# A change to a kernel

A Trainium2 kernel in raw Bass. Each change is traced through the code before it is run; then its result is given, and at the end why.

## The inputs

From the reference program:

~~~python
kernel_name = 'mk_adj_seq_d1_adj_r2_32b762'
~~~

The reference program's inputs, by name, type and shape:

~~~text
x: float32 [32, 256, 256]
adj: bool [32, 256, 256]
L0_gnn_ln1_g: float32 [256]
L0_gnn_ln1_b: float32 [256]
L0_gnn_ln2_g: float32 [256]
L0_gnn_ln2_b: float32 [256]
L0_gnn_Wq: float32 [256, 256]
L0_gnn_bq: float32 [256]
L0_gnn_Wk: float32 [256, 256]
L0_gnn_bk: float32 [256]
L0_gnn_Wv: float32 [256, 256]
L0_gnn_bv: float32 [256]
L0_gnn_Wo: float32 [256, 256]
L0_gnn_bo: float32 [256]
L0_gnn_W1: float32 [256, 1024]
L0_gnn_b1: float32 [1024]
L0_gnn_W2: float32 [1024, 256]
L0_gnn_b2: float32 [256]
~~~

## The kernel

This version passes the check below. Parts that the changes do not touch are left out, as marked.

~~~python
from contextlib import ExitStack
import concourse.bass as bass
from concourse import mybir
ALU = mybir.AluOpType
ACT = mybir.ActivationFunctionType
AX = mybir.AxisListType
F32 = mybir.dt.float32
F32R = mybir.dt.float32r
U8 = mybir.dt.uint8
P = 128
HEADS = 8
# ... lines 12 to 24 stand in the diff
        self.groups = groups
        self.looped = (3, groups - 1)
    def has(self, j, back):
        return not isinstance(j, int) or 0 <= j - back < self.groups
    def units(self, j):
        def there(name):
            if name.startswith("W2"):
                return self.has(j, 2)
# ... lines 33 to 41 stand in the diff
            return sum(self.bank(n) == bank for n in self.units(k))
        def before(k):
            return sum(in_iteration(i) for i in range(k))
        first = self.looped[0]
        units = self.units(j - back if isinstance(j, int) else first)
# ... lines 47 to 51 left out
def wait(engine, semaphore, count):
    if isinstance(count, int) and count <= 0:
        return
    engine.wait_ge(semaphore, count)
def copied(step, by_act):
    return sum((s in COPIED_BY_ACT) == by_act for s in range(step + 1))
def gnn_block(nc, x, adj, columns, bo_row, b2_row, wq, wk, wv, wo, w1, w2, out):
    B, S, H = x.shape
    FF = w1.shape[1]
    HD = H // HEADS
    KC = H // P
    FC = FF // P
    GB = 2
    G = B // GB
    QT = S // P
    TOK = GB * S
    TILES = TOK // P
    QUADS = GB * KC
# ... lines 70 to 76 stand in the diff
    with ExitStack() as ctx:
        def sb(name, shape, dt=F32):
            return ctx.enter_context(nc.sbuf_tensor(name, shape, dt))
        def psum(name):
# ... lines 81 to 83 left out
        split = {}
# ... lines 85 to 87 left out
        cols = sb("cols", [P, columns.shape[1]])
        qk_bias = sb("qk_bias", [P, 4])
        bv_col = sb("bv_col", [P, KC])
        b1_col = sb("b1_col", [P, FC])
        bo_all = sb("bo_all", [P, H])
        b2_all = sb("b2_all", [P, H])
# ... lines 94 to 105 stand in the diff
        neg_max = sb("neg_max", [P, STEPS, QT])
        row_sum = sb("row_sum", [P, STEPS, QT])
        row_inv = sb("row_inv", [P, 4, QT])
        inv_wide = sb("inv_wide", [P, QT, 4, HD])
        probs = sb("probs", [P, 4, QT, S])
        probs_t = sb("probs_t", [P, 8, 512])
        inv_t = sb("inv_t", [P, 2, S])
# ... lines 113 to 118 stand in the diff
        hidden = sb("hidden", [P, 2, TOK])
        hid_hi = sb("hid_hi", [P, FC, TOK], F32R)
        hid_lo = sb("hid_lo", [P, FC, TOK], F32R)
        stats1 = sb("stats1", [P, TILES, 6])
        stats2 = sb("stats2", [P, TILES, 6])
# ... lines 124 to 129 left out
        raw = {
# ... lines 131 to 137 left out
        G1, BE1, G2, BE2, BQ, BK, BV, B1 = 0, 2, 4, 6, 8, 10, 12, 14
        score_bank = [psum(f"score_bank{i}") for i in range(2)]
        pt_bank = [psum(f"pt_bank{i}") for i in range(2)]
# ... lines 141 to 146 left out
        bias_mm, biases_ready, bv_ready, bv_spread = (
            sem("bias_mm"), sem("biases_ready"), sem("bv_ready"), sem("bv_spread"))
        hi_by_dve, hi_by_act, weights_split = sem("hi_by_dve"), sem("hi_by_act"), sem("weights_split")
# ... lines 150 to 155 left out
        norm1_hi_ready, norm2_hi_ready = sem("norm1_hi_ready"), sem("norm2_hi_ready")
        proj_hi_ready = sem("proj_hi_ready")
        stacked = [sem(f"stacked{c}") for c in range(KC)]
        mask_ready = sem("mask_ready")
# ... lines 160 to 164 left out
        x_biased, result_seeded = sem("x_biased"), sem("result_seeded")
        hid_hi_ready, hid_lo_ready = sem("hid_hi_ready"), sem("hid_lo_ready")
        stored = sem("stored")
        filled = [sem(f"filled{i}") for i in range(DENSE_BANKS)]
        read = [sem(f"read{i}") for i in range(DENSE_BANKS)]
        def run(engine, body, first=0):
            lo, hi = plan.looped
# ... lines 172 to 177 left out
        def carried(engine):
            engine.sem_inc(passed, 1)
        def wait_filled(engine, j, unit, back=0):
            wait(engine, filled[plan.bank(unit)], plan.uses(j, unit, back))
        def wait_free(engine, j, unit):
            wait(engine, read[plan.bank(unit)], plan.uses(j, unit) - 1)
        def wait_read(engine, j, unit, back=0):
            wait(engine, read[plan.bank(unit)], plan.uses(j, unit, back))
        def bank_of(unit):
            return dense[plan.bank(unit)]
        block = ctx.enter_context(nc.Block())
        @block.sync
        def _(sp):
            sp.dma_start(cols[:], columns).then_inc(consts_in, 16)
            sp.dma_start(bo_all[:], bo_row.partition_broadcast(P)).then_inc(consts_in, 16)
            sp.dma_start(b2_all[:], b2_row.partition_broadcast(P)).then_inc(consts_in, 16)
            sp.dma_start(norm1[:], x_dram[:, 0:TILES]).then_inc(x_ln1_in, 16)
            for name, w in (("wq", wq), ("wk", wk), ("wv", wv), ("wo", wo), ("w1", w1), ("w2", w2)):
                sp.dma_start(raw[name], w.rearrange("(c p) n -> p c n", p=P)).then_inc(w_in[name], 16)
# ... lines 197 to 202 stand in the diff
                if plan.has(j, 0):
                    wait(sp, mask_ready, j)
                    carried(sp)
                    sp.dma_start(adj_u8[:], adj_dram[:, bass.ds(j * TILES, TILES)]).then_inc(adj_in, 16)
                if plan.has(j, 2):
                    for u in range(GB):
                        wait_read(sp, j, f"W2_{u}")
                        carried(sp)
                        sp.dma_start(out_dram[:, bass.ds((j - 2) * TILES + QT * u, QT)],
                                     result[:, QT * u:QT * u + QT]).then_inc(stored, 16)
                if plan.has(j, -1):
                    wait_filled(sp, j, "LN1T1")
                    carried(sp)
                    sp.dma_start(norm1[:], x_dram[:, bass.ds((j + 1) * TILES, TILES)]).then_inc(x_ln1_in, 16)
                if plan.has(j, 0):
# ... lines 218 to 234 stand in the diff
        def _(pe):
            def beta_products(bank, names, beta):
                column = 0
                for name in names:
                    pe.wait_ge(w_in[name], 16)
                    for m in range(split[name][0].shape[2] // P):
                        for k in range(KC):
                            last = pe.matmul(bank[:, column:column + 1], raw[name][:, k, P * m:P * m + P],
                                             cols[:, beta + k:beta + k + 1], start=(k == 0), stop=(k == KC - 1))
                        column += 1
                last.then_inc(bias_mm, 1)
# ... lines 246 to 248 left out
            def three(bank, lhs, rhs, chunks, release=None):
                n = 0
                for c in range(chunks):
                    for a, b in ((0, 0), (0, 1), (1, 0)):
                        last = pe.matmul(bank, lhs(a, c), rhs(b, c), start=(n == 0), stop=(n == 3 * chunks - 1))
# ... lines 254 to 271 stand in the diff
                wait(pe, probs_ready, 2 * (STEPS * a + t + 1))
                before, turns = (t - 2, a) if t >= 2 else (t - 2 + STEPS, a - 1)
                if before in COPIED_BY_ACT:
                    wait(pe, pt_by_act, turns * copied(STEPS - 1, True) + copied(before, True))
                else:
                    wait(pe, pt_by_dve, turns * copied(STEPS - 1, False) + copied(before, False))
                for k in range(QT):
                    for q in range(QT):
                        last = pe.transpose(pt_bank[t % 2][:, S * k + P * q:S * k + P * q + P],
                                            probs[:, t % 4, q, P * k:P * k + P], ident[:])
                last.then_inc(pt_filled, 1)
            def values(j, quad):
# ... lines 284 to 291 left out
                for k in range(QT):
                    for g in range(4):
                        h = 4 * c + g
                        last = pe.matmul(pv_bank[HD * g:HD * g + HD, S * (quad % 2):S * (quad % 2) + S],
# ... lines 296 to 298 left out
                last.then_inc(pv_done, 1)
            def turn_inverse(j, quad):
                unit = f"RT{quad}"
                wait(pe, wide_ready, QUADS * (j - 1) + quad + 1)
                wait_free(pe, j, unit)
                for q in range(QT):
# ... lines 305 to 324 stand in the diff
                source, ready, group = (norm1, norm1_ready, j) if which == 1 else (norm2, norm2_ready, j - 1)
                wait_free(pe, j, unit)
                for t in range(TILES):
                    if k == 0:
                        wait(pe, ready, TILES * group + t + 1)
                    last = pe.transpose(bank_of(unit)[:, P * t:P * t + P], source[:, t, P * k:P * k + P], ident[:])
                last.then_inc(filled[plan.bank(unit)], 1)
            def project(j, m):
                unit, w = f"QK{m}", split["wk" if m % 2 else "wq"]
                if m == 0:
                    wait_read(pe, j, "LN1T0")
# ... lines 336 to 349 stand in the diff
                done = QUADS * (j - 1) + KC * (b + 1)
                wait(pe, attn_hi_ready, done)
                wait(pe, attn_lo_ready, done)
                wait_free(pe, j, unit)
                for t in range(QT):
                    tile = QT * b + t
                    three(bank_of(unit)[:, H * t:H * t + H], lambda a, k: att[a][:, k, P * tile:P * tile + P],
                          lambda c, k: split["wo"][c][:, k, :], KC, filled[plan.bank(unit)] if t == QT - 1 else None)
            def mlp_in(j, f):
                unit, w = f"W1_{f}", split["w1"]
                if f == 0:
# ... lines 361 to 420 stand in the diff
        def _(act):
            for name in ("wo", "w2"):
                act.wait_ge(w_in[name], 16)
                nc.scalar.copy(split[name][0][:], raw[name]).then_inc(hi_by_act, 1)
            def exps(j, t):
                a = j - 1
                for q in range(QT):
                    wait(act, max_ready, 2 * (STEPS * a + t) + q + 1)
# ... lines 429 to 431 left out
            def copy_turned(j, t):
                if t not in COPIED_BY_ACT:
                    return
                a = j - 1
                wait(act, pt_filled, STEPS * a + t + 1)
                wait(act, pv_done, QUADS * a + t // 4 - 1)
                nc.scalar.copy(probs_t[:, t % 8, :], pt_bank[t % 2][:]).then_inc(pt_by_act, 1)
            def copy_inverse(j, quad):
                unit = f"RT{quad}"
                wait_filled(act, j, unit)
                wait(act, attn_ready, QUADS * (j - 1) + quad - 1)
# ... lines 443 to 467 stand in the diff
                unit = f"V{b}"
                wait_filled(act, j, unit)
                wait(act, pv_done, QUADS * j)
                nc.scalar.copy(v_nat[:, b].rearrange("p t h -> p (t h)"),
                               bank_of(unit)[:]).then_inc(read[plan.bank(unit)], 1)
            def gelu(j, f):
                unit = f"W1_{f}"
                wait_filled(act, j, unit)
                wait(act, hid_hi_ready, FC * (j - 1) + f - 1)
                wait(act, hid_lo_ready, FC * (j - 1) + f - 1)
                nc.scalar.activation(hidden[:, f % 2, :], bank_of(unit)[:], ACT.Gelu, bias=b1_col[:, f:f + 1],
                                     scale=1.0).then_inc(read[plan.bank(unit)], 1)
            def body(j):
# ... lines 481 to 515 stand in the diff
        @block.vector
        def _(dve):
            def split_weight(number, name, gain=None):
                hi, lo = split[name]
                dve.wait_ge(w_in[name], 16)
                if gain is None:
                    dve.wait_ge(hi_by_act, {"wo": 1, "w2": 2}[name])
                    nc.vector.tensor_tensor(lo[:], raw[name], hi[:].bitcast(F32), ALU.subtract).then_inc(weights_split, 1)
# ... lines 524 to 527 left out
                for k in range(KC):
                    dve.wait_ge(hi_by_dve, KC * number + k + 1)
                    last = nc.vector.scalar_tensor_tensor(
# ... lines 531 to 533 left out
            def row_statistics(source, stats, step, moments, ready, first, count, group):
                for t in range(first, first + count):
                    nc.vector.bn_stats(stats[:, t, :], source[:, t, :]).then_inc(step, 1)
                for t in range(first, first + count):
                    wait(dve, step, TILES * group + t + 1)
                    carried(dve)
                    last = nc.vector.bn_aggr(moments[:, t, :], stats[:, t, :])
                last.then_inc(ready, 1)
            def ln1_statistics(j):
                wait(dve, x_ln1_in, 16 * (j + 2))
                row_statistics(norm1, stats1, stats1_step, moments1, moments1_ready, 0, TILES, j + 1)
            def ln1_normalise(j):
                wait(dve, rstd1_ready, j + 2)
# ... lines 547 to 561 stand in the diff
                for q in range(QT):
                    nc.vector.tensor_tensor_reduce(probs[:, t % 4, q, :], score_bank[t % 2][:, S * q:S * q + S], mask_add[:, QT * b + q, :], -SCALE, HUGE, ALU.add,
                                                   ALU.min, neg_max[:, t, q:q + 1]).then_inc(max_ready, 1)
            def copy_turned(j, t):
                if t in COPIED_BY_ACT:
                    return
                a = j - 1
                wait(dve, pt_filled, STEPS * a + t + 1)
                wait(dve, pv_done, QUADS * a + t // 4 - 1)
                nc.vector.tensor_copy(probs_t[:, t % 8, :], pt_bank[t % 2][:]).then_inc(pt_by_dve, 1)
            def invert(j, quad):
                a = j - 1
                wait(dve, probs_ready, 2 * (STEPS * a + 4 * quad + 4))
                nc.vector.reciprocal(row_inv[:], row_sum[:, 4 * quad:4 * quad + 4, :]).then_inc(inv_ready, 1)
                if quad > 0:
                    wait_filled(dve, j, f"RT{quad - 1}")
                wait(dve, inv_ready, QUADS * a + quad + 1)
                nc.vector.tensor_copy(inv_wide[:], row_inv[:].rearrange("p g q -> p q g").unsqueeze(3)
                                      .broadcast_to([P, QT, 4, HD])).then_inc(wide_ready, 1)
            def normalise(j, quad):
                wait(dve, pv_done, QUADS * (j - 1) + quad + 1)
                wait_read(dve, j, f"RT{quad}")
                wait(dve, attn_hi_ready, QUADS * (j - 1) + quad - 1)
                nc.vector.tensor_tensor(attn[:, quad % 2, :], pv_bank[:, S * (quad % 2):S * (quad % 2) + S],
                                        inv_t[:, quad % 2, :], ALU.mult).then_inc(attn_ready, 1)
            def split_attn(j, quad):
                b, c = quad // KC, quad % KC
                wait(dve, attn_ready, QUADS * (j - 1) + quad + 1)
                wait(dve, attn_hi_ready, QUADS * (j - 1) + quad + 1)
                nc.vector.tensor_tensor(attn_lo[:, c, S * b:S * b + S], attn[:, quad % 2, :],
                                        attn_hi[:, c, S * b:S * b + S].bitcast(F32),
# ... lines 593 to 609 stand in the diff
                wait_filled(dve, j, unit)
                tiles = x_mid[:, QT * b:QT * b + QT, :].rearrange("p t h -> p (t h)")
                nc.vector.tensor_tensor(tiles, bank_of(unit)[:], tiles, ALU.add).then_inc(read[plan.bank(unit)], 1)
                wait_read(dve, j, unit)
                row_statistics(x_mid, stats2, stats2_step, moments2, moments2_ready, QT * b, QT, j - 1)
            def add_mlp(j, half):
                unit = f"W2_{half}"
                wait(dve, result_seeded, j - 1)
                wait_filled(dve, j, unit)
                tiles = result[:, QT * half:QT * half + QT, :].rearrange("p t h -> p (t h)")
                nc.vector.tensor_tensor(tiles, bank_of(unit)[:], tiles, ALU.add).then_inc(read[plan.bank(unit)], 1)
            def round_hidden(j, f):
                wait_read(dve, j, f"W1_{f}")
                nc.vector.tensor_copy(hid_hi[:, f, :], hidden[:, f % 2, :]).then_inc(hid_hi_ready, 1)
            def body(j):
# ... lines 625 to 679 stand in the diff
                    split_weight(None, "w2")
            dve.wait_ge(consts_in, 16 * 3)
            split_weight(0, "wq", G1)
# ... lines 683 to 685 left out
            nc.vector.tensor_tensor(bv_col[:], pv_bank[:, 4:4 + KC], cols[:, BV:BV + KC], ALU.add).then_inc(bv_ready, 1)
# ... lines 687 to 692 left out
        def _(pool):
# ... lines 694 to 699 left out
            def inverse_deviation(moments, var, var_ready, rstd, ready, first, count, number):
                tiles = slice(first, first + count)
                carried(pool)
                nc.gpsimd.tensor_scalar(var[:, tiles], moments[:, tiles, 1], LN_EPS, 1.0, ALU.add,
                                        ALU.mult).then_inc(var_ready, 1)
# ... lines 705 to 711 stand in the diff
                    wait(pool, x_mid_in, 16 * j)
                    nc.gpsimd.tensor_tensor(x_mid[:], x_mid[:], bo_all[:].unsqueeze(1).broadcast_to([P, TILES, H]),
                                            ALU.add).then_inc(x_biased, 1)
                if now:
                    wait(pool, adj_in, 16 * (j + 1))
                    wait(pool, max_ready, 2 * STEPS * j)
                    carried(pool)
                    nc.gpsimd.tensor_scalar(mask_add[:], adj_u8[:], -1.0, MASKED, ALU.add,
                                            ALU.mult).then_inc(mask_ready, 1)
                if before:
                    for b in range(GB):
# ... lines 723 to 737 stand in the diff
def columns_of(*vectors):
    import numpy as np
    return np.ascontiguousarray(np.concatenate([v.reshape(-1, P).T for v in vectors], axis=1))
# ... lines 741 to 761 left out
~~~

## The check

Each version is built for the chip and then run in the instruction-level simulator with its race detector on. The run must end, and the outputs must be finite and agree with the reference within bounds. A version can fail by a data race, a semaphore race, a deadlock, NaN or inf, wrong values, a read of memory that it has not written, or a refusal by the build. The simulator fills memory that was never written with NaN and refuses most reads of bytes that still belong to an earlier tile.

## Change 1, to the kernel above

~~~diff
--- before.py
+++ after.py
@@ -12,13 +12,13 @@
 LN_EPS = 1e-5
 MASKED = 1e30
 HUGE = 3e38
-DENSE_UNITS = (
-    ["W2_0", "RT0", "W2_1", "RT1", "RT2", "LN1T0", "LN1T1", "QK0", "QK1", "RT3"]
-    + ["Wo0", "QK2", "Wo1", "QK3", "V0", "V1", "LN2T0", "LN2T1"]
-    + [f"W1_{f}" for f in range(8)]
-)
+DENSE_BANK = {
+    "W2_0": 0, "RT0": 1, "W2_1": 2, "RT1": 1, "RT2": 1, "LN1T0": 0, "LN1T1": 1, "RT3": 0, "QK0": 2,
+    "QK1": 1, "Wo0": 0, "Wo1": 2, "QK2": 1, "QK3": 0, "V0": 2, "LN2T0": 1, "LN2T1": 0, "V1": 2,
+    "W1_0": 1, "W1_1": 0, "W1_2": 2, "W1_3": 1, "W1_4": 0, "W1_5": 2, "W1_6": 1, "W1_7": 0,
+}
 DENSE_BANKS = 3
-COPIED_BY_ACT = (0, 3, 6, 8, 11, 14)
+COPIED_BY_ACT = (0, 2, 5, 7, 9, 12, 14)
 STEPS = 16
 class Plan:
     def __init__(self, groups):
@@ -33,9 +33,9 @@
             if name[:2] in ("RT", "Wo", "W1") or name.startswith("LN2"):
                 return self.has(j, 1)
             return self.has(j, 0)
-        return [n for n in DENSE_UNITS if there(n)]
+        return [n for n in DENSE_BANK if there(n)]
     def bank(self, name):
-        return DENSE_UNITS.index(name) % DENSE_BANKS
+        return DENSE_BANK[name]
     def uses(self, j, name, back=0):
         bank = self.bank(name)
         def in_iteration(k):
@@ -70,7 +70,7 @@
     assert (KC, FC, QT, HD, STEPS) == (2, 8, 2, 32, GB * HEADS)
     plan = Plan(G)
     SCALE = float(HD) ** -0.5
-    STACK_DMAS = 2 * 4 * 4
+    STACK_DMAS = 4 * 4
     x_dram = x.rearrange("b (t p) h -> p (b t) h", p=P)
     out_dram = out.rearrange("b (t p) h -> p (b t) h", p=P)
     adj_dram = adj.rearrange("b (t p) k -> p (b t) k", p=P)
@@ -94,12 +94,10 @@
         ident = sb("ident", [P, P])
         neg_half = sb("neg_half", [P, TILES])
         norm1 = sb("norm1", [P, TILES, H])
-        norm_hi = sb("norm_hi", [P, KC, TOK], F32R)
-        norm_lo = sb("norm_lo", [P, KC, TOK], F32R)
-        proj_hi = sb("proj_hi", [P, 4, TOK], F32R)
-        proj_lo = sb("proj_lo", [P, 4, TOK], F32R)
-        q_stack = sb("q_stack", [P, HEADS, TOK], F32R)
-        k_stack = sb("k_stack", [P, HEADS, TOK], F32R)
+        norm1_hi = sb("norm1_hi", [P, KC, TOK], F32R)
+        norm1_lo = sb("norm1_lo", [P, KC, TOK], F32R)
+        proj = sb("proj", [P, KC, 4, TOK], F32R)
+        stack = sb("stack", [P, 2, HEADS, TOK], F32R)
         v_nat = sb("v_nat", [P, GB, QT, H])
         adj_u8 = sb("adj_u8", [P, TILES, S], U8)
         mask_add = sb("mask_add", [P, TILES, S])
@@ -113,6 +111,7 @@
         attn = sb("attn", [P, 2, S])
         attn_hi = sb("attn_hi", [P, KC, TOK], F32R)
         attn_lo = sb("attn_lo", [P, KC, TOK], F32R)
+        norm2_hi, norm2_lo = attn_hi, attn_lo
         x_mid = sb("x_mid", [P, TILES, H])
         norm2 = sb("norm2", [P, TILES, H])
         result = sb("result", [P, TILES, H])
@@ -197,6 +196,7 @@
             def body(j):
                 if plan.has(j, 1):
                     wait(sp, norm2_ready, TILES * (j - 1))
+                    carried(sp)
                     wait(sp, result_seeded, j - 1)
                     carried(sp)
                     sp.dma_start(x_mid[:], x_dram[:, bass.ds((j - 1) * TILES, TILES)]).then_inc(x_mid_in, 16)
@@ -218,17 +218,14 @@
                     wait(sp, scores_ready, STEPS * j)
                     carried(sp)
                     for c in range(KC):
-                        for m, stack, hi_rows, lo_rows in ((2 * c, q_stack, (0, 1), (2, 3)),
-                                                           (2 * c + 1, k_stack, (0, 2), (1, 3))):
-                            for part, rows in ((proj_hi, hi_rows), (proj_lo, lo_rows)):
-                                if part is proj_hi:
-                                    wait(sp, proj_hi_ready, 4 * j + m + 1)
-                                else:
-                                    wait_read(sp, j, f"QK{m}")
-                                for r in rows:
-                                    for g in range(4):
-                                        sp.dma_start(stack[HD * r:HD * r + HD, 4 * c + g].bitcast(F32),
-                                                     part[HD * g:HD * g + HD, m].bitcast(F32)).then_inc(stacked[c], 16)
+                        wait_read(sp, j, f"QK{2 * c}")
+                        carried(sp)
+                        wait_read(sp, j, f"QK{2 * c + 1}")
+                        carried(sp)
+                        for r, parts in enumerate((slice(0, 3, 2), slice(0, 4, 3), slice(1, 3, 1), slice(1, 4, 2))):
+                            for g in range(4):
+                                sp.dma_start(stack[HD * r:HD * r + HD, :, 4 * c + g].bitcast(F32),
+                                             proj[HD * g:HD * g + HD, c, parts].bitcast(F32)).then_inc(stacked[c], 16)
             run(sp, body)
             sp.wait_ge(stored, 16 * GB * G)
         @block.tensor
@@ -254,18 +251,19 @@
                         n += 1
                 if release is not None:
                     last.then_inc(release, 1)
-            norm = (norm_hi, norm_lo)
+            ln1 = (norm1_hi, norm1_lo)
+            ln2 = (norm2_hi, norm2_lo)
             att = (attn_hi, attn_lo)
             hid = (hid_hi, hid_lo)
-            def scores(j, t):
-                a, b, h = j - 1, t // HEADS, t % HEADS
+            def scores(a, t):
+                b, h = t // HEADS, t % HEADS
                 if t in (0, 4):
                     wait(pe, stacked[t // 4], 16 * STACK_DMAS * (a + 1))
                 wait(pe, max_ready, 2 * (STEPS * a + t - 1))
                 for q in range(QT):
                     last = pe.matmul(score_bank[t % 2][:, S * q:S * q + S],
-                                     q_stack[:, h, S * b + P * q:S * b + P * q + P],
-                                     k_stack[:, h, S * b:S * b + S], start=True, stop=True)
+                                     stack[:, 0, h, S * b + P * q:S * b + P * q + P],
+                                     stack[:, 1, h, S * b:S * b + S], start=True, stop=True)
                 last.then_inc(scores_ready, 1)
             def turn(j, t):
                 a = j - 1
@@ -305,20 +303,18 @@
                     last = pe.transpose(bank_of(unit)[:, P * q:P * q + P],
                                         inv_wide[:, q].rearrange("p g d -> p (g d)"), ident[:])
                 last.then_inc(filled[plan.bank(unit)], 1)
-            def mlp_out(j, half, piece):
-                unit = f"W2_{half}"
-                if piece == 0:
+            def mlp_out(j, half, piece, u):
+                unit, tile = f"W2_{half}", QT * half + u
+                if piece == 0 and u == 0:
                     wait_free(pe, j, unit)
-                if half == 0:
+                if half == 0 and u == 0:
                     wait(pe, hid_hi_ready, FC * (j - 2) + piece + 1)
                     wait(pe, hid_lo_ready, FC * (j - 2) + piece + 1)
-                for u in range(QT):
-                    tile = QT * half + u
-                    for n, (a, b) in enumerate(((0, 0), (0, 1), (1, 0))):
-                        last = pe.matmul(bank_of(unit)[:, H * u:H * u + H], hid[a][:, piece, P * tile:P * tile + P],
-                                         split["w2"][b][:, piece, :], start=(piece == 0 and u == 0 and n == 0),
-                                         stop=(piece == FC - 1 and n == 2), skip_group_check=True)
-                if piece == FC - 1:
+                for n, (a, b) in enumerate(((0, 0), (0, 1), (1, 0))):
+                    last = pe.matmul(bank_of(unit)[:, H * u:H * u + H], hid[a][:, piece, P * tile:P * tile + P],
+                                     split["w2"][b][:, piece, :], start=(piece == 0 and u == 0 and n == 0),
+                                     stop=(piece == FC - 1 and n == 2), skip_group_check=True)
+                if piece == FC - 1 and u == QT - 1:
                     last.then_inc(filled[plan.bank(unit)], 1)
             def turn_norm(j, which, k):
                 unit = f"LN{which}T{k}"
@@ -336,14 +332,14 @@
                     wait_read(pe, j, "LN1T1")
                 wait_free(pe, j, unit)
                 c = m // 2
-                three(bank_of(unit)[:], lambda a, k: w[a][:, k, P * c:P * c + P], lambda b, k: norm[b][:, k, :],
+                three(bank_of(unit)[:], lambda a, k: w[a][:, k, P * c:P * c + P], lambda b, k: ln1[b][:, k, :],
                       KC, filled[plan.bank(unit)])
             def project_v(j, b):
                 unit = f"V{b}"
                 wait_free(pe, j, unit)
                 for t in range(QT):
                     tile = QT * b + t
-                    three(bank_of(unit)[:, H * t:H * t + H], lambda a, k: norm[a][:, k, P * tile:P * tile + P],
+                    three(bank_of(unit)[:, H * t:H * t + H], lambda a, k: ln1[a][:, k, P * tile:P * tile + P],
                           lambda c, k: split["wv"][c][:, k, :], KC, filled[plan.bank(unit)] if t == QT - 1 else None)
             def project_out(j, b):
                 unit = f"Wo{b}"
@@ -361,60 +357,63 @@
                     wait_read(pe, j, "LN2T0")
                     wait_read(pe, j, "LN2T1")
                 wait_free(pe, j, unit)
-                three(bank_of(unit)[:], lambda a, k: w[a][:, k, P * f:P * f + P], lambda b, k: norm[b][:, k, :],
+                three(bank_of(unit)[:], lambda a, k: w[a][:, k, P * f:P * f + P], lambda b, k: ln2[b][:, k, :],
                       KC, filled[plan.bank(unit)])
             def body(j):
                 now, before, two_before = plan.has(j, 0), plan.has(j, 1), plan.has(j, 2)
                 if isinstance(j, int) and j == 0:
                     pe.wait_ge(weights_split, 3)
                 if isinstance(j, int) and j == 1:
-                    beta_products(score_bank[0], ("w1",), BE2)
+                    beta_products(pt_bank[0], ("w1",), BE2)
                     pe.wait_ge(w_in["wo"], 16)
                     pe.wait_ge(bv_spread, 1)
                     for k in range(KC):
-                        last = pe.matmul(score_bank[1][:, 0:H], inv_t[:, 0, P * k:P * k + P], raw["wo"][:, k, :],
+                        last = pe.matmul(pt_bank[1][:, 0:H], inv_t[:, 0, P * k:P * k + P], raw["wo"][:, k, :],
                                          start=(k == 0), stop=(k == KC - 1))
                     last.then_inc(bias_mm, 1)
                     pe.wait_ge(biases_ready, 3)
                     pe.wait_ge(weights_split, 6)
                 for t in range(STEPS):
-                    if before:
-                        scores(j, t)
-                        if t % 4 == 2 and t > 2:
-                            turn_inverse(j, (t - 6) // 4)
+                    if before and t + 2 < STEPS:
+                        scores(j - 1, t + 2)
                     if two_before:
-                        mlp_out(j, t // 8, t % 8)
-                    if before:
-                        if t >= 2:
-                            turn(j, t - 2)
-                        if t % 4 == 3 and t > 3:
-                            values(j, (t - 7) // 4)
-                if before:
-                    turn(j, 14)
-                if now:
-                    turn_norm(j, 1, 0)
+                        mlp_out(j, t // 8, t % 8, 0)
+                    if before and t >= 1:
+                        turn(j, t - 1)
+                    if now and t == 14:
+                        turn_norm(j, 1, 0)
+                    if two_before:
+                        mlp_out(j, t // 8, t % 8, 1)
+                    if before and t % 4 == 2 and t > 2:
+                        turn_inverse(j, (t - 6) // 4)
+                        values(j, (t - 6) // 4)
+                if now:
                     turn_norm(j, 1, 1)
                 if before:
                     turn(j, 15)
+                    turn_inverse(j, 3)
                 if now:
                     project(j, 0)
+                if before:
+                    values(j, 3)
+                if now:
                     project(j, 1)
                 if before:
-                    turn_inverse(j, 3)
-                    values(j, 3)
                     project_out(j, 0)
+                    project_out(j, 1)
                 if now:
                     project(j, 2)
-                if before:
-                    project_out(j, 1)
-                if now:
                     project(j, 3)
                     project_v(j, 0)
-                    project_v(j, 1)
                 if before:
                     turn_norm(j, 2, 0)
                     turn_norm(j, 2, 1)
-                    for f in range(FC):
+                if now:
+                    project_v(j, 1)
+                for f in range(FC):
+                    if now and f >= FC - 2:
+                        scores(j, f - (FC - 2))
+                    if before:
                         mlp_in(j, f)
             run(pe, body)
         @block.scalar
@@ -443,25 +442,23 @@
                 nc.scalar.copy(inv_t[:, quad % 2, :], bank_of(unit)[:, 0:S]).then_inc(read[plan.bank(unit)], 1)
             def split_attn(j, quad):
                 b, c = quad // KC, quad % KC
-                if quad == 0:
-                    if plan.has(j, 2):
-                        wait_filled(act, j, "Wo1", back=1)
+                if quad == 0 and plan.has(j, 2):
+                    wait_filled(act, j, "W1_7", back=1)
                 wait(act, attn_ready, QUADS * (j - 1) + quad + 1)
                 nc.scalar.copy(attn_hi[:, c, S * b:S * b + S], attn[:, quad % 2, :]).then_inc(attn_hi_ready, 1)
             def split_norm(j, which, k):
                 unit = f"LN{which}T{k}"
                 wait_filled(act, j, unit)
-                if k == 0 and which == 1 and plan.has(j, 2):
-                    wait_filled(act, j, "W1_7", back=1)
-                if k == 0 and which == 2 and plan.has(j, 0):
-                    wait_filled(act, j, "V1")
-                nc.scalar.copy(norm_hi[:, k, :], bank_of(unit)[:]).then_inc(norm1_hi_ready if which == 1 else norm2_hi_ready, 1)
+                hi, ready = (norm1_hi, norm1_hi_ready) if which == 1 else (norm2_hi, norm2_hi_ready)
+                if which == 2 and k == 0:
+                    wait_filled(act, j, "Wo1")
+                nc.scalar.copy(hi[:, k, :], bank_of(unit)[:]).then_inc(ready, 1)
             def split_proj(j, m):
                 unit = f"QK{m}"
                 wait_filled(act, j, unit)
                 if m % 2 == 0:
                     wait(act, stacked[m // 2], 16 * STACK_DMAS * j)
-                nc.scalar.activation(proj_hi[:, m, :], bank_of(unit)[:], ACT.Identity,
+                nc.scalar.activation(proj[:, m // 2, 2 * (m % 2), :], bank_of(unit)[:], ACT.Identity,
                                      bias=qk_bias[:, 2 * (m % 2) + m // 2:2 * (m % 2) + m // 2 + 1],
                                      scale=1.0).then_inc(proj_hi_ready, 1)
             def copy_v(j, b):
@@ -481,35 +478,39 @@
                 now, before = plan.has(j, 0), plan.has(j, 1)
                 if isinstance(j, int) and j == 0:
                     act.wait_ge(biases_ready, 1)
-                if before:
-                    for t in range(STEPS + 2):
+                for t in range(STEPS + 1):
+                    if before:
+                        if t == 0 and isinstance(j, int) and j == 1:
+                            act.wait_ge(biases_ready, 3)
                         if t < STEPS:
-                            if t == 0 and isinstance(j, int) and j == 1:
-                                act.wait_ge(weights_split, 6)
-                                act.wait_ge(biases_ready, 3)
                             exps(j, t)
-                        if t >= 2:
-                            copy_turned(j, t - 2)
-                        if t >= 7 and t % 4 == 3:
-                            copy_inverse(j, (t - 7) // 4)
-                        if t >= 9 and t % 4 == 1:
-                            split_attn(j, (t - 9) // 4)
-                if now:
-                    split_norm(j, 1, 0)
+                        if t % 4 == 0 and t >= 8:
+                            split_attn(j, (t - 8) // 4)
+                        if t >= 1:
+                            copy_turned(j, t - 1)
+                        if t % 4 == 2 and t > 2:
+                            copy_inverse(j, (t - 6) // 4)
+                    if now and t == 15:
+                        split_norm(j, 1, 0)
+                if now:
                     split_norm(j, 1, 1)
+                if before:
+                    copy_inverse(j, 3)
+                if now:
                     split_proj(j, 0)
+                if before:
+                    split_attn(j, 3)
+                if now:
                     split_proj(j, 1)
-                if before:
-                    copy_inverse(j, 3)
-                    split_attn(j, 3)
-                if now:
                     split_proj(j, 2)
                     split_proj(j, 3)
                     copy_v(j, 0)
-                    copy_v(j, 1)
                 if before:
                     split_norm(j, 2, 0)
                     split_norm(j, 2, 1)
+                if now:
+                    copy_v(j, 1)
+                if before:
                     for f in range(FC):
                         gelu(j, f)
             run(act, body)
@@ -547,15 +548,15 @@
                 for t in range(TILES):
                     nc.vector.tensor_scalar(norm1[:, t, :], norm1[:, t, :], moments1[:, t, 0:1], rstd1[:, t:t + 1],
                                             ALU.subtract, ALU.mult).then_inc(norm1_ready, 1)
-            def ln2_normalise(j):
-                for t in range(TILES):
+            def ln2_normalise(j, b):
+                for t in range(QT * b, QT * b + QT):
                     wait(dve, rstd2_ready, GB * (j - 1) + t // QT + 1)
                     nc.vector.tensor_scalar(norm2[:, t, :], x_mid[:, t, :], moments2[:, t, 0:1], rstd2[:, t:t + 1],
                                             ALU.subtract, ALU.mult).then_inc(norm2_ready, 1)
-            def maxima(j, t):
-                a, b = j - 1, t // HEADS
+            def maxima(a, t):
+                b = t // HEADS
                 if t == 0:
-                    wait(dve, mask_ready, j)
+                    wait(dve, mask_ready, a + 1)
                 wait(dve, scores_ready, STEPS * a + t + 1)
                 wait(dve, pt_filled, STEPS * a + t - 3)
                 carried(dve)
@@ -593,17 +594,18 @@
                                         ALU.subtract).then_inc(attn_lo_ready, 1)
             def split_norm(j, which, k):
                 unit = f"LN{which}T{k}"
-                ready, group = (norm1_hi_ready, j) if which == 1 else (norm2_hi_ready, j - 1)
+                hi, lo, ready, group = ((norm1_hi, norm1_lo, norm1_hi_ready, j) if which == 1 else
+                                        (norm2_hi, norm2_lo, norm2_hi_ready, j - 1))
                 wait(dve, ready, KC * group + k + 1)
-                nc.vector.tensor_tensor(norm_lo[:, k, :], bank_of(unit)[:], norm_hi[:, k, :].bitcast(F32),
+                nc.vector.tensor_tensor(lo[:, k, :], bank_of(unit)[:], hi[:, k, :].bitcast(F32),
                                         ALU.subtract).then_inc(read[plan.bank(unit)], 1)
             def split_proj(j, m):
                 unit = f"QK{m}"
                 wait(dve, proj_hi_ready, 4 * j + m + 1)
                 nc.vector.scalar_tensor_tensor(
-                    out=proj_lo[:, m, :], in0=bank_of(unit)[:],
+                    out=proj[:, m // 2, 2 * (m % 2) + 1, :], in0=bank_of(unit)[:],
                     scalar=qk_bias[:, 2 * (m % 2) + m // 2:2 * (m % 2) + m // 2 + 1],
-                    in1=proj_hi[:, m, :].bitcast(F32), op0=ALU.add, op1=ALU.subtract).then_inc(read[plan.bank(unit)], 1)
+                    in1=proj[:, m // 2, 2 * (m % 2), :].bitcast(F32), op0=ALU.add, op1=ALU.subtract).then_inc(read[plan.bank(unit)], 1)
             def add_attention(j, b):
                 unit = f"Wo{b}"
                 wait(dve, x_biased, j)
@@ -625,55 +627,58 @@
                 now, before, two_before, after = (plan.has(j, back) for back in (0, 1, 2, -1))
                 if isinstance(j, int) and j == 1:
                     dve.wait_ge(bias_mm, 2)
-                    nc.vector.tensor_tensor(b1_col[:], score_bank[0][:, 0:FC], cols[:, B1:B1 + FC],
+                    nc.vector.tensor_tensor(b1_col[:], pt_bank[0][:, 0:FC], cols[:, B1:B1 + FC],
                                             ALU.add).then_inc(biases_ready, 1)
                     dve.wait_ge(bias_mm, 3)
-                    nc.vector.tensor_tensor(bo_all[:], score_bank[1][:, 0:H], bo_all[:], ALU.add).then_inc(biases_ready, 1)
-                for t in range(STEPS + 2):
+                    nc.vector.tensor_tensor(bo_all[:], pt_bank[1][:, 0:H], bo_all[:], ALU.add).then_inc(biases_ready, 1)
+                for t in range(STEPS + 1):
                     if two_before and t == 9:
                         add_mlp(j, 0)
                     if two_before and t == 16:
                         add_mlp(j, 1)
-                    if not before:
-                        continue
-                    if t < STEPS:
-                        maxima(j, t)
-                    if t >= 2:
-                        copy_turned(j, t - 2)
-                    if t >= 5 and t % 4 == 1:
-                        invert(j, (t - 5) // 4)
-                    if t >= 8 and t % 4 == 0:
-                        normalise(j, (t - 8) // 4)
-                    if t >= 9 and t % 4 == 1:
-                        split_attn(j, (t - 9) // 4)
-                if now:
-                    split_norm(j, 1, 0)
+                    if before:
+                        if t + 2 < STEPS:
+                            maxima(j - 1, t + 2)
+                        if t >= 1:
+                            copy_turned(j, t - 1)
+                        if t % 4 == 0 and t > 0:
+                            invert(j, (t - 4) // 4)
+                        if t % 4 == 3 and t > 3:
+                            normalise(j, (t - 7) // 4)
+                        if t % 4 == 0 and t >= 8:
+                            split_attn(j, (t - 8) // 4)
+                    if now and t == 16:
+                        split_norm(j, 1, 0)
+                if now:
                     split_norm(j, 1, 1)
                     split_proj(j, 0)
-                    split_proj(j, 1)
                 if before:
                     normalise(j, 3)
                     split_attn(j, 3)
+                if now:
+                    split_proj(j, 1)
+                if before:
                     add_attention(j, 0)
+                    add_attention(j, 1)
                 if now:
                     split_proj(j, 2)
                 if before:
-                    add_attention(j, 1)
+                    ln2_normalise(j, 0)
                 if now:
                     split_proj(j, 3)
                 if before:
-                    ln2_normalise(j)
+                    ln2_normalise(j, 1)
                     split_norm(j, 2, 0)
                     split_norm(j, 2, 1)
-                    for f in range(FC // 2):
+                for f in range(FC):
+                    if before:
                         round_hidden(j, f)
-                if after:
-                    ln1_statistics(j)
-                if before:
-                    for f in range(FC // 2, FC):
-                        round_hidden(j, f)
-                if after:
-                    ln1_normalise(j)
+                    if after and f == 2:
+                        ln1_statistics(j)
+                    if after and f == 5:
+                        ln1_normalise(j)
+                    if now and f >= FC - 3 and f < FC - 1:
+                        maxima(j, f - (FC - 3))
                 if isinstance(j, int) and j == 0:
                     split_weight(3, "w1", G2)
                     split_weight(None, "wo")
@@ -705,7 +710,11 @@
                 wait(pool, var_ready, number)
                 nc.gpsimd.tensor_tensor(rstd[:, tiles], var[:, tiles], neg_half[:, tiles], ALU.pow).then_inc(ready, 1)
             def body(j):
-                now, before, after = (plan.has(j, back) for back in (0, 1, -1))
+                now, before, two_before, after = (plan.has(j, back) for back in (0, 1, 2, -1))
+                if two_before:
+                    wait(pool, stored, 16 * GB * (j - 2))
+                    nc.gpsimd.tensor_tensor(result[:], x_mid[:], b2_all[:].unsqueeze(1).broadcast_to([P, TILES, H]),
+                                            ALU.add).then_inc(result_seeded, 1)
                 if before:
                     if isinstance(j, int) and j == 1:
                         pool.wait_ge(biases_ready, 3)
@@ -723,15 +732,12 @@
                         wait(pool, moments2_ready, GB * (j - 1) + b + 1)
                         inverse_deviation(moments2, var2, var2_ready, rstd2, rstd2_ready, QT * b, QT,
                                           GB * (j - 1) + b + 1)
-                    wait(pool, stored, 16 * GB * (j - 1))
-                    nc.gpsimd.tensor_tensor(result[:], x_mid[:], b2_all[:].unsqueeze(1).broadcast_to([P, TILES, H]),
-                                            ALU.add).then_inc(result_seeded, 1)
                 for f in range(FC):
                     if before:
                         wait(pool, hid_hi_ready, FC * (j - 1) + f + 1)
                         nc.gpsimd.tensor_tensor(hid_lo[:, f, :], hidden[:, f % 2, :], hid_hi[:, f, :].bitcast(F32),
                                                 ALU.subtract).then_inc(hid_lo_ready, 1)
-                    if after and f == FC // 2:
+                    if after and f == 3:
                         wait(pool, moments1_ready, j + 2)
                         inverse_deviation(moments1, var1, var1_ready, rstd1, rstd1_ready, 0, TILES, j + 2)
             run(pool, body, first=-1)
~~~

### Trace

1. The diff, hunk by hunk.
- `DENSE_BANK` replaces the modulo rule over 3 dense banks. `COPIED_BY_ACT` gains a step, and `bank` and `units` follow.
- `STACK_DMAS` goes from 32 to 16.
- `norm1_hi/lo`, `proj` and `stack` replace six buffers; `norm2_hi/lo` alias `attn_hi/lo`.
- SP: one `carried` is added, and the stack DMAs move both parts at once.
- PE: `scores(a, t)` runs two steps ahead, `mlp_out` is split by `u`, early biases move to `pt_bank`, and units are reordered.
- ACT: waits change in `split_attn` and `split_norm`, the output of `split_proj` moves, and the body is reordered.
- DVE: `ln2_normalise` is split, `maxima` runs ahead, and the body is reordered.
- Pool: `result` is seeded one iteration later, and the LN1 deviation moves to f == 3.

2. Does dictionary order match issue order per bank?
- Bank 0 lists W2_0, LN1T0, RT3, Wo0, QK3, LN2T1, W1_1, W1_4, W1_7. PE fills W2_0 (t 0-7), LN1T0 (t=14), RT3, Wo0, QK3, LN2T1, then W1.
- Bank 1 lists RT0, RT1, RT2, LN1T1, QK1, QK2, LN2T0, W1_0, W1_3, W1_6. PE issues these at t=6, 10, 14, then in that order.
- Bank 2 lists W2_1, QK0, Wo1, V0, V1, W1_2, W1_5, which is also the PE order.

All three agree, so `uses` counts what happens.

3. Stack contents. `proj` parts are q hi 0, q lo 1, k hi 2, k lo 3. The four slices give (0,2), (0,3), (1,2), (1,3). The old rows gave q hi on 0,1 and k hi on 0,2, the same products. Both sides are [32, 2, 512], and the partition is dim 0. There are 4*4 = 16 DMAs per c, so group a ends at 256(a+1), as waited. The removed `proj_hi_ready` wait is covered: `wait_read` on QK is met by the DVE lo write, which itself waited on `proj_hi_ready`. The old stack is protected by `wait(sp, scores_ready, STEPS * j)`. Old `proj` is protected by ACT's `stacked` wait at even m, and DVE follows ACT.

4. The alias `norm2_hi = attn_hi`. Could LN2 overwrite attention while Wo reads it? `wait_filled(act, j, "Wo1")` comes first, and Wo1 completes after Wo0 on PE. DVE writes `norm2_lo` only after `norm2_hi_ready`. In the next iteration ACT quad 0 waits for W1_7 with back=1, the last reader. DVE's `attn_lo` waits on `attn_hi_ready` behind that. Closed both ways.

5. `norm1_hi` lost its wait on earlier readers. ACT issued `copy_v(j-1, 1)`, which waited on filled V1, the last PE read of `ln1`. ACT's later write is behind that wait, and `norm1_lo` is behind `norm1_hi_ready`.

6. Early scores, j=0. PE at f=6 waits for stacked[0] >= 256, at f=7 for max_ready 0. DVE `maxima(0,0)` at f=5 waits for mask_ready 1, written by Pool in body 0. At j=3, `scores(3,0)` waits for max_ready 2*(48-1)=94, which is step 14 of group 2. `maxima(3,0)` needs pt_filled 45, the turn of step 13 that last held slot 0 (step 12 needs 45 too). 16*3-3=45 counts turns 0-12 of group 2, exactly the slot's last reader. Pool's next mask waits for max_ready 32j, after all readers.

7. Can f=5 stall everything? DVE waits for scores 0. PE needs mlp_in(5) first, bank 2, freed by gelu(2). PE then issues scores(0), and mlp_in(6) needs gelu(3), whose waits are hid counts 2. Scores 1 follows, then `maxima(j,1)` at f=6. Gelu(7) needs six hidden rounds, and rounds 0-5 precede that wait. No cycle. Pool at f=3 needs `moments1_ready`, issued by DVE after round 2; `ln1_normalise` at f=5 needs Pool after hid_lo 3. Closed.

8. Main loop, middle trip. Invert(0) is at DVE t=4, RT0 and values(0) at PE t=6, the inverse copy at ACT t=6, normalise(0) at DVE t=7, split at t=8. Step 8's copy at t=9 needs pv_done 1, available from t=6. PE t=14 LN1T0 needs W2_0 read, done by DVE at t=9. Copies alternate by `copied`, which recomputes both totals from the new tuple.

9. Tail. DVE t=16 does add_mlp(1), copy 15, invert(3), split_attn(2), then LN1T0. PE does LN1T1, turn 15, and RT3 waits for LN1T0 read and wide 4. ACT wrote norm1_hi 0 at t=15. PE QK0 waits for W2_1 read and LN1T1 read. DVE `split_proj(0)` then `normalise(3)` needs values(3), placed after QK0 on PE. ACT attn 3 precedes its QK1; PE issues QK1 before Wo0. QK2 needs QK1 read, which DVE issues before add_attention. V0 needs Wo1 read. V1 needs V0 copied, before ACT's LN2 splits. Each wait points backwards.

10. `result` seeding. Pool body j waits for stored 32(j-2), writes from `x_mid` of the previous iteration, and counts to j-1. SP waits for result_seeded j-1 before refilling `x_mid`; DVE add_mlp waits for the same. The seed sees the updated x_mid because Pool waited on `moments2_ready` in body j-1.

11. First iteration overlap with the weights. `raw` aliases are left out (lines 131-137). `maxima(0, 0..1)` now write `probs` in iteration 0, before `split_weight(3, "w1", G2)` and the later PE reads of raw w1 and wo. If raw w1 or wo lived in `probs[:, 0]` or `probs[:, 1]`, they would be destroyed. No printed line shows that. ACT's dropped `weights_split` 6 wait is replaced by `biases_ready` 3, incremented by DVE after its splits. The early products moved to `pt_bank`, whose first turn is after `pe.wait_ge(biases_ready, 3)`, so unread scores survive.

12. Space. `proj` is 16 KiB and `stack` 32 KiB per partition, equal to what they replace; nothing grows. Pool touches SBUF only.

13. Weighing: the riskiest new access is the aliased `norm2_hi` over `attn_hi`, closed by `wait_filled(act, j, "Wo1")` and W1_7 back=1. The residual doubt is the unseen raw placement against early `probs` writes. The forecast is a pass.

Verdict before the run: it passes the check (chance of passing: 75 in 100).

### Result

The version passed the check.

## Why change 1 passed

A near version failed with a data race:

~~~text
RaceCondition: Single-core race (core 0)
WRITE(norm_hi) without proper synchronization with prior op READ(norm_hi) which is PE instruction #300, but this WRITE is only synchronized with PE instructions through #294.
Prior Instruction I-830 :  PE Matmult out=[dt.float32@dense2_set:[[512, 128], [1, 256]]] in=[dt.float32r@wv_lo_set:[[512, 128], [1, 256]], dt.float32r@norm_hi_set+256:[[1024, 128], [1, 128]]] start_tensor_calc=False stop_tensor_calc=False tile_size=(128, 128) tile_position=(0, 0) 
Current Instruction I-3290 : ACT TensorCopy wait:S[filled2]>=6 out=[dt.float32r@norm_hi_set:[[1024, 128], [1, 512]]] in=[dt.float32@dense1_set:[[512, 128], [1, 512]]]  update:S[norm2_hi_ready]++1
~~~

From that version to this one (the hunks that bear on the fault; 4 others are left out):

~~~diff
--- before.py
+++ after.py
@@ -95,6 +95,6 @@
         neg_half = sb("neg_half", [P, TILES])
         norm1 = sb("norm1", [P, TILES, H])
-        norm_hi = sb("norm_hi", [P, KC, TOK], F32R)
-        norm_lo = sb("norm_lo", [P, KC, TOK], F32R)
+        norm1_hi = sb("norm1_hi", [P, KC, TOK], F32R)
+        norm1_lo = sb("norm1_lo", [P, KC, TOK], F32R)
         proj = sb("proj", [P, KC, 4, TOK], F32R)
         stack = sb("stack", [P, 2, HEADS, TOK], F32R)
@@ -112,4 +112,5 @@
         attn_hi = sb("attn_hi", [P, KC, TOK], F32R)
         attn_lo = sb("attn_lo", [P, KC, TOK], F32R)
+        norm2_hi, norm2_lo = attn_hi, attn_lo
         x_mid = sb("x_mid", [P, TILES, H])
         norm2 = sb("norm2", [P, TILES, H])
@@ -338,5 +340,5 @@
                 for t in range(QT):
                     tile = QT * b + t
-                    three(bank_of(unit)[:, H * t:H * t + H], lambda a, k: norm[a][:, k, P * tile:P * tile + P],
+                    three(bank_of(unit)[:, H * t:H * t + H], lambda a, k: ln1[a][:, k, P * tile:P * tile + P],
                           lambda c, k: split["wv"][c][:, k, :], KC, filled[plan.bank(unit)] if t == QT - 1 else None)
             def project_out(j, b):
@@ -441,7 +443,6 @@
             def split_attn(j, quad):
                 b, c = quad // KC, quad % KC
-                if quad == 0:
-                    if plan.has(j, 2):
-                        wait_filled(act, j, "Wo1", back=1)
+                if quad == 0 and plan.has(j, 2):
+                    wait_filled(act, j, "W1_7", back=1)
                 wait(act, attn_ready, QUADS * (j - 1) + quad + 1)
                 nc.scalar.copy(attn_hi[:, c, S * b:S * b + S], attn[:, quad % 2, :]).then_inc(attn_hi_ready, 1)
@@ -449,9 +450,8 @@
                 unit = f"LN{which}T{k}"
                 wait_filled(act, j, unit)
-                if k == 0 and which == 1 and plan.has(j, 2):
-                    wait_filled(act, j, "W1_7", back=1)
-                if k == 0 and which == 2 and plan.has(j, 0):
-                    wait_filled(act, j, "V0")
-                nc.scalar.copy(norm_hi[:, k, :], bank_of(unit)[:]).then_inc(norm1_hi_ready if which == 1 else norm2_hi_ready, 1)
+                hi, ready = (norm1_hi, norm1_hi_ready) if which == 1 else (norm2_hi, norm2_hi_ready)
+                if which == 2 and k == 0:
+                    wait_filled(act, j, "Wo1")
+                nc.scalar.copy(hi[:, k, :], bank_of(unit)[:]).then_inc(ready, 1)
             def split_proj(j, m):
                 unit = f"QK{m}"
~~~

The place most likely to break is the LN2 split by ACT. On PE, `project_v(j, 1)` now follows both LN2 `turn_norm` calls, so V1 may still be reading the LN1 operand when ACT writes the LN2 one.

The near version kept one `norm_hi` and waited with `wait_filled(act, j, "V0")`. Its message fits: bank 2 receives QK0, V0, V1 in iteration 0 and QK0, Wo1, V0 in iteration 1, so `S[filled2]>=6` means V0. The read at `norm_hi_set+256` is tile 2, the first tile of V1, whose fill would be the seventh.

Here V1 reads `norm1_hi`, while ACT writes `norm2_hi`, which is `attn_hi`. The alias has two guards. `wait_filled(act, j, "Wo1")` holds LN2 back until the last attention projection has read it. `wait_filled(act, j, "W1_7", back=1)` holds the next attention split back until the last `mlp_in` product has. `norm1_hi` is rewritten only after ACT's own `copy_v`, which waits for V1.

The deciding rule comes from the message: a write must be synchronized with the prior read. The Trainium skill's tensor-engine page says matmuls complete in program order, so one fill covers earlier reads.

On a chip. No chip run of this version is shown, and a pass in the simulator leaves that open.

The trace in hindsight. The forecast was right. Steps 4 and 5 decided it: they close the alias in both directions and the reuse of `norm1_hi`.

Step 6 is false in "the turn of step 13 that last held slot 0". Slot 0 is `t % 4 == 0`, so step 12 last held it; step 13 sits in slot 1 and its turn would be count 46. The same step's later sentence, turns 0-12 giving 45, is correct.

Step 1 is false in "one `carried` is added" on SP: the diff adds three, one after the `norm2_ready` wait and one after each of the two `wait_read` calls before the stack DMAs. Nothing in the forecast rested on that count.

Step 11 rested on the left-out raw placement; the pass settles that doubt for the simulator: no such fault was reported.

To carry over. When a matmul that reads a shared operand is moved past the producer of that operand's next contents, recount which fill the overwriting engine waits for. If an alias replaces the sharing, check the last reader in both directions, across iterations too.
